# Non-local attention in split float32r: constant setup for the low-part rows and the ones rows, moved between engines

A Trainium2 kernel in raw Bass, reviewed for correctness before it was run.

## The reference

~~~python
import numpy as np
import jax
import jax.numpy as jnp
def _softmax(x, axis=-1):
    return jax.nn.softmax(x, axis=axis)
def _gelu(x):
    return jax.nn.gelu(x, approximate=True)
def _silu(x):
    return jax.nn.silu(x)
def _sigmoid(x):
    return jax.nn.sigmoid(x)
def _layernorm(x, axis=-1, eps=1e-05):
    m = jnp.mean(x, axis=axis, keepdims=True)
    v = jnp.var(x, axis=axis, keepdims=True)
    return (x - m) / jnp.sqrt(v + eps)
def _scatter_add(tgt, idx, src, axis=0):
    return tgt.at[idx].add(src)
def _segment_sum(src, seg, n):
    return jax.ops.segment_sum(src, seg, n)
kernel_name = 'mk_conv_seq_d1_conv_nchw512_r2_c1aab3'
def setup_inputs(seed: int=0):
    np.random.seed(seed)
    _w = jnp.asarray
    def _rec_inputs():
        import jax
        import jax.numpy as jnp
        _gk = jax.random.key(seed)
        x = 7.22e-05 + 1 * jax.random.normal(jax.random.fold_in(_gk, 1), (4, 256, 32, 32), jnp.float32)
        return x
    x = _rec_inputs()
    def _L0_conv_setup():
        import jax, jax.numpy as jnp
        import numpy as np
        C = 256
        CQK = C // 8
        key = jax.random.key(seed)
        ks = jax.random.split(key, 7)
        s = 0.02
        x = jax.random.normal(ks[0], (4, C, 32, 32), dtype=jnp.float32)
        Wq = jax.random.normal(ks[1], (CQK, C), dtype=jnp.float32) * s
        bq = jnp.zeros((CQK,), dtype=jnp.float32)
        Wk = jax.random.normal(ks[2], (CQK, C), dtype=jnp.float32) * s
        bk = jnp.zeros((CQK,), dtype=jnp.float32)
        Wv = jax.random.normal(ks[3], (C, C), dtype=jnp.float32) * s
        bv = jnp.zeros((C,), dtype=jnp.float32)
        return {'x': x, 'Wq': Wq, 'bq': bq, 'Wk': Wk, 'bk': bk, 'Wv': Wv, 'bv': bv}
    _L0_conv_all = _L0_conv_setup()
    _L0_conv_in = {k: v for k, v in _L0_conv_all.items() if k in ('Wq', 'bq', 'Wk', 'bk', 'Wv', 'bv')}
    del _L0_conv_all
    return {'x': x, 'L0_conv_Wq': _L0_conv_in['Wq'], 'L0_conv_bq': _L0_conv_in['bq'], 'L0_conv_Wk': _L0_conv_in['Wk'], 'L0_conv_bk': _L0_conv_in['bk'], 'L0_conv_Wv': _L0_conv_in['Wv'], 'L0_conv_bv': _L0_conv_in['bv']}
def reference(x, L0_conv_Wq, L0_conv_bq, L0_conv_Wk, L0_conv_bk, L0_conv_Wv, L0_conv_bv):
    import jax
    import jax.numpy as jnp
    def _L0_conv_ref(x, Wq, bq, Wk, bk, Wv, bv):
        import jax, jax.numpy as jnp
        import numpy as np
        C = 256
        CQK = C // 8
        B, Cc, W, H = x.shape
        N = W * H
        xf = x.reshape(B, Cc, N)
        q = jnp.einsum('oc,bcn->bon', Wq, xf) + bq[None, :, None]
        k = jnp.einsum('oc,bcn->bon', Wk, xf) + bk[None, :, None]
        v = jnp.einsum('oc,bcn->bon', Wv, xf) + bv[None, :, None]
        scores = jnp.einsum('bqi,bqj->bij', q, k)
        attn = jax.nn.softmax(scores, axis=-1)
        out = jnp.einsum('bcj,bij->bci', v, attn)
        return out.reshape(B, Cc, W, H) + x
    def _gn(v, G=32, eps=1e-05):
        B_, C_, H_, W_ = v.shape
        g = v.reshape(B_, G, C_ // G, H_, W_)
        m = jnp.mean(g, axis=(2, 3, 4), keepdims=True)
        s = jnp.var(g, axis=(2, 3, 4), keepdims=True)
        return ((g - m) / jnp.sqrt(s + eps)).reshape(v.shape)
    def _ln_c(v, eps=1e-06):
        m = jnp.mean(v, axis=1, keepdims=True)
        s = jnp.var(v, axis=1, keepdims=True)
        return (v - m) / jnp.sqrt(s + eps)
    def _ln_t(v, eps=1e-05):
        m = jnp.mean(v, axis=-1, keepdims=True)
        s = jnp.var(v, axis=-1, keepdims=True)
        return (v - m) / jnp.sqrt(s + eps)
    def _to_tokens(v):
        B_, C_, H_, W_ = v.shape
        return v.reshape(B_, C_, H_ * W_).transpose(0, 2, 1)
    def _from_tokens(t, like):
        B_, C_, H_, W_ = like.shape
        return t.transpose(0, 2, 1).reshape(B_, C_, H_, W_)
    x = _L0_conv_ref(x, L0_conv_Wq, L0_conv_bq, L0_conv_Wk, L0_conv_bk, L0_conv_Wv, L0_conv_bv)
    return x
_drawn_inputs = setup_inputs
def setup_inputs(seed=0):
    import zlib
    import numpy as np
    out = dict(_drawn_inputs(seed))
    spreads = {'L0_conv_bq': (0.0, 0.8), 'L0_conv_bk': (0.0, 0.8), 'L0_conv_bv': (0.0, 0.1)}
    factors = {'L0_conv_Wq': 4.268, 'L0_conv_Wk': 4.042, 'L0_conv_Wv': 3.241}
    for name, (base, spread) in spreads.items():
        noise = np.random.default_rng([zlib.crc32(name.encode()), seed]).standard_normal(out[name].shape)
        drawn = base * np.exp(spread * noise) if base else spread * noise
        out[name] = jnp.asarray(drawn.astype(out[name].dtype))
    for name, factor in factors.items():
        out[name] = (out[name] * factor).astype(out[name].dtype)
    return out
~~~

## The kernel before

This version failed with a data race:

~~~text
RaceCondition: Serialization hazard (Pool instruction with Q7 core 2 writing SBUF partitions 96-111 then Pool instruction with Q7 core 0 writing SBUF partitions 96-111): the earlier instruction is Pool instruction #8 and engine Pool is only synchronized with Pool instructions through #4 when the current instruction issues; two Q7 cores both reading, or both writing, the same 16 SBUF partitions at the same time can corrupt data and hang the Pool engine (seen on trn2 hardware). Make the Pool engine wait for the earlier instruction's completion before it issues the current one.
Earlier instruction:
I-184 :  PL Memset out=[dt.float32@lo_rows_set+64:[[1, 64], [1, 1]]] mode=Const constant=1065353216  update:S[consts]++1
Current instruction:
I-185 :  PL Memset out=[dt.float32@ones_set+98304:[[1024, 32], [1, 1024]]] mode=Const constant=1065353216  update:S[consts]++1
~~~

~~~python
from contextlib import ExitStack
import concourse.bass as bass
from concourse import mybir
def nonlocal_attention(nc, x, wqk_t, bias_qk, wv_t, bv, out):
    fp32 = mybir.dt.float32
    fp32r = mybir.dt.float32r
    ALU = mybir.AluOpType
    ACT = mybir.ActivationFunctionType
    AX = mybir.AxisListType
    P = 128
    BATCH, C, N = x.shape
    CQK = C // 8
    CT = C // P
    HALF = N // 2
    JT = N // P
    TH = JT // 2
    PER = 2 * JT
    RING = 4
    SHIFT = 3 * CQK
    K_A = SHIFT
    K_B = SHIFT + 2
    DMA = 16
    HI, LO = 0, 1
    x_v = x.rearrange("b (t p) n -> b p t n", p=P)
    out_v = out.rearrange("b (t p) n -> b p t n", p=P)
    ctx = ExitStack()
    with ctx:
        def sb(name, shape, dt=fp32):
            return ctx.enter_context(nc.sbuf_tensor(name, shape, dt))
        def sem(name):
            return ctx.enter_context(nc.semaphore(name))
        x_sb = sb("x_sb", [P, BATCH, CT, N])
        x_hi = sb("x_hi", [P, CT, N], fp32r)
        x_lo = sb("x_lo", [P, CT, N], fp32r)
        wqk = sb("wqk", [P, CT, P])
        wqk_hi = sb("wqk_hi", [P, CT, P], fp32r)
        wqk_lo = sb("wqk_lo", [P, CT, P], fp32r)
        wv = sb("wv", [P, CT, C])
        wv_hi = sb("wv_hi", [P, CT, C], fp32r)
        wv_lo = sb("wv_lo", [P, CT, C], fp32r)
        bias = sb("bias", [P, 1])
        lo_rows = sb("lo_rows", [P, 1])
        lo_bias = sb("lo_bias", [P, 1])
        bv_sb = sb("bv_sb", [P, CT])
        eye = sb("eye", [P, P])
        eye_r = sb("eye_r", [P, P], fp32r)
        ones = sb("ones", [P, N])
        qk_cut = sb("qk_cut", [P, N])
        qk_parts = sb("qk_parts", [P, N], fp32r)
        q_a = sb("q_a", [P, N], fp32r)
        k_a = sb("k_a", [P, N], fp32r)
        q_b = sb("q_b", [P, N], fp32r)
        k_b = sb("k_b", [P, N], fp32r)
        v_hi = sb("v_hi", [P, JT, C], fp32r)
        v_lo = sb("v_lo", [P, JT, C], fp32r)
        dump = sb("dump", [P, N])
        negmax = sb("negmax", [P, JT])
        rowsum = sb("rowsum", [P, JT])
        logsum = sb("logsum", [P, JT])
        shift = sb("shift", [P, JT])
        shift_parts = sb("shift_parts", [P, JT, 2], fp32r)
        w_full = sb("w_full", [P, RING, HALF])
        w_hi = sb("w_hi", [P, RING, HALF], fp32r)
        w_lo = sb("w_lo", [P, RING, HALF], fp32r)
        o_sb = sb("o_sb", [P, 2, CT, HALF])
        acc = [ctx.enter_context(nc.psum_tensor(f"acc{c}", [P, HALF], fp32)) for c in range(CT)]
        st = [ctx.enter_context(nc.psum_tensor(f"st{i}", [P, HALF], fp32)) for i in range(2)]
        slot = [ctx.enter_context(nc.psum_tensor(f"slot{i}", [P, N], fp32)) for i in range(2)]
        x0_in = [sem("x0_in0"), sem("x0_in1")]
        x_in = sem("x_in")
        wqk_in = sem("wqk_in")
        wv_in = sem("wv_in")
        small_in = sem("small_in")
        consts = sem("consts")
        eye_made = sem("eye_made")
        wcut = sem("wcut")
        wsplit = sem("wsplit")
        x_cut = sem("x_cut")
        x_split = sem("x_split")
        qk_ready = sem("qk_ready")
        qk_cut_done = sem("qk_cut_done")
        qk_split = sem("qk_split")
        a_in = [sem("a_in0"), sem("a_in1")]
        qb_in = [sem("qb_in0"), sem("qb_in1")]
        kb_in = [sem("kb_in0"), sem("kb_in1")]
        scores_ready = sem("scores_ready")
        negmax_ready = sem("negmax_ready")
        rowsum_ready = sem("rowsum_ready")
        logsum_ready = sem("logsum_ready")
        shift_full = sem("shift_full")
        shift_cut = sem("shift_cut")
        shift_ready = sem("shift_ready")
        row_ready = sem("row_ready")
        row_put = sem("row_put")
        v_ready = sem("v_ready")
        v_cut = sem("v_cut")
        v_split = sem("v_split")
        st_ready = sem("st_ready")
        exp_done = sem("exp_done")
        w_cut = sem("w_cut")
        w_split = sem("w_split")
        av_done = sem("av_done")
        acc_read = sem("acc_read")
        out_sent = [sem("out_sent0"), sem("out_sent1")]
        sp_passed = sem("sp_passed")
        pool_passed = sem("pool_passed")
        PRE = RING
        def cols(h):
            return slice(h * HALF, (h + 1) * HALF)
        block = ctx.enter_context(nc.Block())
        @block.sync
        def _(sp):
            sp.dma_start(wqk[:, :, :], wqk_t.rearrange("(t p) m -> p t m", p=P)).then_inc(wqk_in, DMA)
            for h in range(2):
                sp.dma_start(x_sb[:, 0, :, cols(h)], x_v[0, :, :, cols(h)]).then_inc(x0_in[h], DMA)
            sp.dma_start(wv[:, :, :], wv_t.rearrange("(t p) m -> p t m", p=P)).then_inc(wv_in, DMA)
            def stack(dst, row, src_row, h, done):
                sp.dma_start(dst[row * CQK:(row + 1) * CQK, cols(h)].bitcast(fp32),
                             qk_parts[src_row * CQK:(src_row + 1) * CQK, cols(h)].bitcast(fp32)).then_inc(done, DMA)
            def q_stack(dst, h, done):
                for row, src in enumerate((0, 2, 0)):
                    stack(dst, row, src, h, done)
            def k_stack(dst, h, done):
                for row, src in enumerate((1, 1, 3)):
                    stack(dst, row, src, h, done)
            def wait(done, count):
                sp.wait_ge(done, count)
                sp.sem_inc(sp_passed, 1)
            def stacks_a(b, first):
                for h in range(2):
                    wait(qk_split, 2 * b + h + 1)
                    if h == 0 and not first:
                        wait(scores_ready, JT * b)
                    q_stack(q_a, h, a_in[h])
                    k_stack(k_a, h, a_in[h])
            stacks_a(0, True)
            for h in range(2):
                q_stack(q_b, h, qb_in[h])
                k_stack(k_b, h, kb_in[h])
            def send(b, h):
                wait(acc_read, 2 * (2 * b + h) + 2)
                sp.dma_start(out_v[b, :, :, cols(h)], o_sb[:, h, :, :]).then_inc(out_sent[h], DMA)
            with sp.Fori(0, BATCH - 1) as b:
                stacks_a(b + 1, False)
                wait(st_ready, PER * b + JT)
                q_stack(q_b, 0, qb_in[0])
                send(b, 0)
                wait(st_ready, PER * b + JT + TH)
                k_stack(k_b, 0, kb_in[0])
                wait(st_ready, PER * b + PER)
                k_stack(k_b, 1, kb_in[1])
                q_stack(q_b, 1, qb_in[1])
                send(b, 1)
            send(BATCH - 1, 0)
            send(BATCH - 1, 1)
            for h in range(2):
                sp.wait_ge(out_sent[h], DMA * BATCH)
        @block.gpsimd
        def _(pool):
            pool.dma_start(bias[:, :], bias_qk).then_inc(small_in, DMA)
            pool.dma_start(bv_sb[:, :], bv).then_inc(small_in, DMA)
            nc.gpsimd.memset(lo_rows[0:2 * CQK, :], 0.0).then_inc(consts, 1)
            nc.gpsimd.memset(lo_rows[2 * CQK:4 * CQK, :], 1.0).then_inc(consts, 1)
            nc.gpsimd.memset(ones[SHIFT:SHIFT + 32, :], 1.0).then_inc(consts, 1)
            nc.gpsimd.memset(eye[:, :], 0.0).then_inc(eye_made, 1)
            pool.wait_ge(eye_made, 1)
            nc.gpsimd.affine_select(out=eye[:, :], in_=eye[:, :], compare_op=ALU.not_equal, fill=1.0,
                                    base=0, pattern=[[-1, P]], channel_multiplier=1).then_inc(eye_made, 1)
            for b in range(1, BATCH):
                pool.dma_start(x_sb[:, b, :, :], x_v[b]).then_inc(x_in, DMA)
                pool.wait_ge(x_in, DMA * b)
            with pool.Fori(0, BATCH - 1) as b:
                for h in range(2):
                    if h == 0:
                        pool.wait_ge(v_ready, 2 * b + 2)
                        pool.sem_inc(pool_passed, 1)
                    nc.gpsimd.tensor_copy(x_hi[:, :, cols(h)], x_sb[:, b + 1, :, cols(h)]).then_inc(x_cut, 1)
                for h in range(2):
                    pool.wait_ge(x_cut, 2 * b + h + 3)
                    pool.sem_inc(pool_passed, 1)
                    nc.gpsimd.tensor_tensor(x_lo[:, :, cols(h)], x_sb[:, b + 1, :, cols(h)],
                                            x_hi[:, :, cols(h)].bitcast(fp32), ALU.subtract).then_inc(x_split, 1)
        @block.scalar
        def _(act):
            act.preload_act_table_set("natural_log_exp_and_others")
            act.wait_ge(wqk_in, DMA)
            nc.scalar.activation(wqk_hi[:, :, :], wqk[:, :, :], ACT.Copy).then_inc(wcut, 1)
            for h in range(2):
                act.wait_ge(x0_in[h], DMA)
                nc.scalar.activation(x_hi[:, :, cols(h)], x_sb[:, 0, :, cols(h)], ACT.Copy).then_inc(x_cut, 1)
            act.wait_ge(wv_in, DMA)
            nc.scalar.activation(wv_hi[:, :, :], wv[:, :, :], ACT.Copy).then_inc(wcut, 1)
            act.wait_ge(eye_made, 2)
            nc.scalar.activation(eye_r[:, :], eye[:, :], ACT.Copy).then_inc(wcut, 1)
            act.wait_ge(consts, 3)
            nc.scalar.activation(k_b[SHIFT:K_B, :], ones[SHIFT:K_B, :], ACT.Copy).then_inc(wcut, 1)
            def cut_qk(b, h, first):
                act.wait_ge(qk_ready, 2 * b + h + 1)
                if first:
                    act.wait_ge(wsplit, 3)
                nc.scalar.activation(qk_cut[:, cols(h)], slot[h][:, 0:HALF], ACT.Identity,
                                     bias=lo_bias[:, :], scale=lo_rows[:, :]).then_inc(qk_cut_done, 1)
            def sum_exp(T, t):
                act.wait_ge(negmax_ready, T + 1)
                nc.scalar.activation(dump[:, :], slot[(t + 1) % 2 if t < TH else t % 2][:, :], ACT.Exp,
                                     bias=negmax[:, t:t + 1], accum_out=rowsum[:, t:t + 1]).then_inc(rowsum_ready, 1)
            def log_sums(b, h):
                act.wait_ge(rowsum_ready, JT * b + TH * h + TH)
                nc.scalar.activation(logsum[:, TH * h:TH * h + TH], rowsum[:, TH * h:TH * h + TH],
                                     ACT.Ln).then_inc(logsum_ready, 1)
            def put_rows(b, h):
                act.wait_ge(row_ready, 2 * b + h + 1)
                nc.scalar.activation(q_b[SHIFT:K_B, cols(h)], slot[0][0:2, 0:HALF], ACT.Copy).then_inc(row_put, 1)
            def cut_v(b, g, first):
                act.wait_ge(v_ready, 2 * b + g + 1)
                if not first:
                    act.wait_ge(av_done, PRE + PER * (b - 1) + JT + TH * g + TH)
                nc.scalar.activation(v_hi[:, TH * g:TH * g + TH, :],
                                     slot[1][:, :].rearrange("p (j c) -> p j c", c=C), ACT.Copy).then_inc(v_cut, 1)
            def exp(n, j):
                act.wait_ge(st_ready, n + 1)
                act.wait_ge(w_split, n + 1)
                nc.scalar.activation(w_full[:, j % RING, :], st[j % 2][:, :], ACT.Exp).then_inc(exp_done, 1)
            for h in range(2):
                cut_qk(0, h, True)
            for t in range(TH):
                sum_exp(t, t)
            log_sums(0, 0)
            cut_v(0, 0, True)
            put_rows(0, 0)
            cut_v(0, 1, True)
            def unit(b, h, more):
                n = PER * b + JT * h
                nh = 1 - h
                nb = b + h
                scores = more or h == 0
                for j in range(JT):
                    exp(n + j, j)
                    if j < TH and scores:
                        sum_exp(JT * nb + TH * nh + j, TH * nh + j)
                    if j == TH - 1 and scores:
                        log_sums(nb, nh)
                    if h == 0 and more and j in (TH, TH + 1):
                        cut_qk(b + 1, j - TH, False)
                    if h == 1 and more and j == TH + 1:
                        cut_v(b + 1, 0, False)
                    if j == JT - 2 and scores:
                        put_rows(nb, nh)
                    if h == 1 and more and j == JT - 1:
                        cut_v(b + 1, 1, False)
            with act.Fori(0, BATCH - 1) as b:
                unit(b, 0, True)
                unit(b, 1, True)
            unit(BATCH - 1, 0, False)
            unit(BATCH - 1, 1, False)
        @block.vector
        def _(dve):
            dve.sem_inc(w_split, PRE)
            dve.wait_ge(wcut, 1)
            nc.vector.tensor_tensor(wqk_lo[:, :, :], wqk[:, :, :], wqk_hi[:, :, :].bitcast(fp32),
                                    ALU.subtract).then_inc(wsplit, 1)
            for h in range(2):
                dve.wait_ge(x_cut, h + 1)
                nc.vector.tensor_tensor(x_lo[:, :, cols(h)], x_sb[:, 0, :, cols(h)],
                                        x_hi[:, :, cols(h)].bitcast(fp32), ALU.subtract).then_inc(x_split, 1)
            dve.wait_ge(wcut, 2)
            nc.vector.tensor_tensor(wv_lo[:, :, :], wv[:, :, :], wv_hi[:, :, :].bitcast(fp32),
                                    ALU.subtract).then_inc(wsplit, 1)
            dve.wait_ge(small_in, 2 * DMA)
            dve.wait_ge(consts, 2)
            nc.vector.tensor_tensor(lo_bias[:, :], bias[:, :], lo_rows[:, :], ALU.mult).then_inc(wsplit, 1)
            def split_qk(b, h, first):
                dve.wait_ge(qk_cut_done, 2 * b + h + 1)
                if not first:
                    dve.wait_ge(qb_in[h], 3 * DMA * b)
                    dve.wait_ge(kb_in[h], 3 * DMA * b)
                nc.vector.scalar_tensor_tensor(out=qk_parts[:, cols(h)], in0=slot[h][:, 0:HALF], scalar=bias[:, :],
                                               in1=qk_cut[:, cols(h)], op0=ALU.add, op1=ALU.subtract).then_inc(qk_split, 1)
            def row_max(T, t):
                dve.wait_ge(scores_ready, T + 1)
                nc.vector.tensor_reduce(out=negmax[:, t:t + 1], in_=slot[(t + 1) % 2 if t < TH else t % 2][:, :],
                                        op=ALU.max, axis=AX.X, negate=True).then_inc(negmax_ready, 1)
            def shifts(b, h, step):
                part = slice(TH * h, TH * h + TH)
                if step == 0:
                    dve.wait_ge(logsum_ready, 2 * b + h + 1)
                    nc.vector.tensor_tensor(shift[:, part], negmax[:, part], logsum[:, part],
                                            ALU.subtract).then_inc(shift_full, 1)
                elif step == 1:
                    dve.wait_ge(shift_full, 2 * b + h + 1)
                    nc.vector.tensor_copy(shift_parts[:, part, HI], shift[:, part]).then_inc(shift_cut, 1)
                else:
                    dve.wait_ge(shift_cut, 2 * b + h + 1)
                    nc.vector.tensor_tensor(shift_parts[:, part, LO], shift[:, part],
                                            shift_parts[:, part, HI].bitcast(fp32), ALU.subtract).then_inc(shift_ready, 1)
            def split_v(b, g):
                dve.wait_ge(v_cut, 2 * b + g + 1)
                part = slice(TH * g, TH * g + TH)
                nc.vector.tensor_tensor(v_lo[:, part, :], slot[1][:, :].rearrange("p (j c) -> p j c", c=C),
                                        v_hi[:, part, :].bitcast(fp32), ALU.subtract).then_inc(v_split, 1)
            def cut_w(n, j):
                dve.wait_ge(exp_done, n + 1)
                dve.wait_ge(av_done, n + 1)
                nc.vector.tensor_copy(w_hi[:, j % RING, :], w_full[:, j % RING, :]).then_inc(w_cut, 1)
            def split_w(n, j):
                dve.wait_ge(w_cut, n + 1)
                nc.vector.tensor_tensor(w_lo[:, j % RING, :], w_full[:, j % RING, :],
                                        w_hi[:, j % RING, :].bitcast(fp32), ALU.subtract).then_inc(w_split, 1)
            def finish(b, h, c):
                dve.wait_ge(av_done, PRE + PER * b + JT * h + JT)
                if c == 0:
                    dve.wait_ge(out_sent[h], DMA * b)
                nc.vector.scalar_tensor_tensor(out=o_sb[:, h, c, :], in0=acc[c][:, :], scalar=bv_sb[:, c:c + 1],
                                               in1=x_sb[:, b, c, cols(h)], op0=ALU.add, op1=ALU.add).then_inc(acc_read, 1)
            for h in range(2):
                split_qk(0, h, True)
            for t in range(TH):
                row_max(t, t)
            for step in range(3):
                shifts(0, 0, step)
            split_v(0, 0)
            split_v(0, 1)
            def unit(b, h, more):
                n = PER * b + JT * h
                nh = 1 - h
                nb = b + h
                scores = more or h == 0
                for j in range(JT):
                    cut_w(n + j, j)
                    if j < TH and scores:
                        row_max(JT * nb + TH * nh + j, TH * nh + j)
                    split_w(n + j, j)
                    if h == 0 and more and j in (TH, TH + 1):
                        split_qk(b + 1, j - TH, False)
                    if h == 1 and more and j == TH + 1:
                        split_v(b + 1, 0)
                    if TH <= j < TH + 3 and scores:
                        shifts(nb, nh, j - TH)
                for c in range(CT):
                    finish(b, h, c)
                if h == 1 and more:
                    split_v(b + 1, 1)
            with dve.Fori(0, BATCH - 1) as b:
                unit(b, 0, True)
                unit(b, 1, True)
            unit(BATCH - 1, 0, False)
            unit(BATCH - 1, 1, False)
        @block.tensor
        def _(pe):
            pe.sem_inc(av_done, PRE)
            def group(dst, terms):
                for i, (lhs, rhs) in enumerate(terms):
                    last = nc.tensor.matmul(dst, lhs, rhs, start=(i == 0), stop=(i == len(terms) - 1))
                return last
            def project_qk(b, h, first):
                if first:
                    pe.wait_ge(wsplit, 1)
                    pe.wait_ge(x_split, h + 1)
                else:
                    pe.wait_ge(x_split, 2 * b + h + 1)
                    pe.wait_ge(rowsum_ready, JT * (b - 1) + JT - 1 + h)
                terms = [(w[:, c, :], xs[:, c, cols(h)]) for c in range(CT)
                         for w, xs in ((wqk_hi, x_hi), (wqk_lo, x_hi), (wqk_hi, x_lo))]
                group(slot[h][:, 0:HALF], terms).then_inc(qk_ready, 1)
            def scores(T, t):
                dst = slot[(t + 1) % 2 if t < TH else t % 2]
                for h in range(2):
                    last = nc.tensor.matmul(dst[:, cols(h)], q_a[0:K_A, t * P:(t + 1) * P], k_a[0:K_A, cols(h)],
                                            start=True, stop=True)
                last.then_inc(scores_ready, 1)
            def project_v(b, g):
                for jj in range(TH):
                    px = slice((TH * g + jj) * P, (TH * g + jj + 1) * P)
                    terms = [(xs[:, c, px], w[:, c, :]) for c in range(CT)
                             for xs, w in ((x_hi, wv_hi), (x_hi, wv_lo), (x_lo, wv_hi))]
                    last = group(slot[1][:, jj * C:(jj + 1) * C], terms)
                last.then_inc(v_ready, 1)
            def rows(b, h, first):
                pe.wait_ge(shift_ready, 2 * b + h + 1)
                for t in range(TH):
                    last = nc.tensor.matmul(slot[0][0:2, t * P:(t + 1) * P], shift_parts[:, TH * h + t, :], eye_r[:, :],
                                            start=True, stop=True)
                last.then_inc(row_ready, 1)
            def scores_t(b, h, j):
                if j == 0:
                    pe.wait_ge(row_put, 2 * b + h + 1)
                    pe.wait_ge(qb_in[h], 3 * DMA * (b + 1))
                    if h == 0:
                        pe.wait_ge(kb_in[0], 3 * DMA * (b + 1))
                if j == TH and h == 0:
                    pe.wait_ge(kb_in[1], 3 * DMA * (b + 1))
                nc.tensor.matmul(st[j % 2][:, :], k_b[0:K_B, j * P:(j + 1) * P], q_b[0:K_B, cols(h)],
                                 start=True, stop=True).then_inc(st_ready, 1)
            def weigh_v(b, h, j):
                n = PER * b + JT * h + j
                r = j % RING
                if h == 0 and j in (0, TH):
                    pe.wait_ge(v_split, 2 * b + 1 + j // TH)
                pe.wait_ge(w_cut, n + 1)
                for c in range(CT):
                    ch = slice(c * P, (c + 1) * P)
                    for v in (v_hi, v_lo):
                        nc.tensor.matmul(acc[c][:, :], v[:, j, ch], w_hi[:, r, :],
                                         start=(j == 0 and v is v_hi), stop=False)
                pe.wait_ge(w_split, PRE + n + 1)
                for c in range(CT):
                    ch = slice(c * P, (c + 1) * P)
                    last = nc.tensor.matmul(acc[c][:, :], v_hi[:, j, ch], w_lo[:, r, :], start=False, stop=(j == JT - 1))
                last.then_inc(av_done, 1)
            for h in range(2):
                project_qk(0, h, True)
            for h in range(2):
                pe.wait_ge(a_in[h], 6 * DMA)
            pe.wait_ge(qk_split, 2)
            for t in range(TH):
                if t >= 2:
                    pe.wait_ge(rowsum_ready, t - 1)
                scores(t, t)
            pe.wait_ge(wsplit, 2)
            pe.wait_ge(rowsum_ready, TH - 1)
            project_v(0, 0)
            pe.wait_ge(wcut, 4)
            pe.wait_ge(rowsum_ready, TH)
            rows(0, 0, True)
            pe.wait_ge(v_split, 1)
            project_v(0, 1)
            for j in range(2):
                scores_t(0, 0, j)
            def unit(b, h, more):
                n = PER * b + JT * h
                nh = 1 - h
                nb = b + h
                has_scores = more or h == 0
                for j in range(JT):
                    if j < TH and has_scores:
                        T = JT * nb + TH * nh + j
                        if j == 0 and h == 0:
                            pe.wait_ge(row_put, 2 * b + 1)
                        elif j == 1 and h == 0:
                            pe.wait_ge(v_split, 2 * b + 2)
                        elif j == 0:
                            for half in range(2):
                                pe.wait_ge(a_in[half], 6 * DMA * (b + 2))
                            pe.wait_ge(qk_split, 2 * b + 4)
                        elif j == 1:
                            pe.wait_ge(row_put, 2 * b + 2)
                        else:
                            pe.wait_ge(rowsum_ready, T - 1)
                        scores(T, TH * nh + j)
                    if h == 0 and more and j in (TH, TH + 1):
                        project_qk(b + 1, j - TH, False)
                    if h == 1 and more and j == TH:
                        pe.wait_ge(rowsum_ready, JT * (b + 1) + TH - 1)
                        project_v(b + 1, 0)
                    if j == 0:
                        pe.wait_ge(acc_read, 2 * (2 * b + h))
                    weigh_v(b, h, j)
                    if j == JT - 2 and has_scores:
                        if h == 0 and more:
                            pe.wait_ge(qk_split, 2 * b + 3)
                        else:
                            pe.wait_ge(rowsum_ready, JT * nb + TH * nh + (TH if h else TH - 1))
                        rows(nb, nh, False)
                    if h == 1 and more and j == JT - 1:
                        pe.wait_ge(v_split, 2 * b + 3)
                        project_v(b + 1, 1)
                    ahead = j + 2
                    if ahead < JT or has_scores:
                        pe.wait_ge(exp_done, n + j + 1)
                        if ahead < JT:
                            scores_t(b, h, ahead)
                        else:
                            scores_t(nb, nh, ahead - JT)
            with pe.Fori(0, BATCH - 1) as b:
                unit(b, 0, True)
                unit(b, 1, True)
            unit(BATCH - 1, 0, False)
            unit(BATCH - 1, 1, False)
_OUT = (4, 256, 32, 32)
def kernel(x, L0_conv_Wq, L0_conv_bq, L0_conv_Wk, L0_conv_bk, L0_conv_Wv, L0_conv_bv):
    import numpy as np
    import concourse.bacc as bacc
    from concourse.bass_utils import run_bass_kernel_spmd
    x, wq, bq, wk, bk, wv, bv = (np.asarray(a) for a in (
        x, L0_conv_Wq, L0_conv_bq, L0_conv_Wk, L0_conv_bk, L0_conv_Wv, L0_conv_bv))
    images, channels = x.shape[:2]
    arrays = {
        "x": np.ascontiguousarray(x.reshape(images, channels, -1)),
        "wqk_t": np.ascontiguousarray(np.concatenate([wq, wk, wq, wk], axis=0).T),
        "bias_qk": np.ascontiguousarray(np.concatenate([bq, bk, bq, bk])[:, None]),
        "wv_t": np.ascontiguousarray(wv.T),
        "bv": np.ascontiguousarray(bv.reshape(-1, 128).T),
    }
    nc = bacc.Bacc("TRN2", target_bir_lowering=False, num_devices=1)
    args = [nc.dram_tensor(n, a.shape, mybir.dt.from_np(a.dtype), kind="ExternalInput").ap() for n, a in arrays.items()]
    out = nc.dram_tensor("out", arrays["x"].shape, mybir.dt.float32, kind="ExternalOutput").ap()
    nonlocal_attention(nc, *args, out)
    r = run_bass_kernel_spmd(nc, [arrays], core_ids=[0])
    return r.results[0]["out"].reshape(x.shape)
~~~

## The change

The kernel computes q, k and v projections, softmax attention and the residual for four images. Operands are split into a rounded float32r part and a float32r remainder, so that fast matmuls keep near-fp32 accuracy. Raw semaphores pipeline one image's attention with the next image's projections. This version moves the three constant memsets (`lo_rows` twice, `ones` once) from the Pool queue to the start of the Vector queue. Pool's cores then no longer write the same partitions from instructions with different start partitions.

~~~diff
--- before.py
+++ after.py
@@ -158,11 +158,8 @@
         @block.gpsimd
         def _(pool):
             pool.dma_start(bias[:, :], bias_qk).then_inc(small_in, DMA)
             pool.dma_start(bv_sb[:, :], bv).then_inc(small_in, DMA)
-            nc.gpsimd.memset(lo_rows[0:2 * CQK, :], 0.0).then_inc(consts, 1)
-            nc.gpsimd.memset(lo_rows[2 * CQK:4 * CQK, :], 1.0).then_inc(consts, 1)
-            nc.gpsimd.memset(ones[SHIFT:SHIFT + 32, :], 1.0).then_inc(consts, 1)
             nc.gpsimd.memset(eye[:, :], 0.0).then_inc(eye_made, 1)
             pool.wait_ge(eye_made, 1)
             nc.gpsimd.affine_select(out=eye[:, :], in_=eye[:, :], compare_op=ALU.not_equal, fill=1.0,
                                     base=0, pattern=[[-1, P]], channel_multiplier=1).then_inc(eye_made, 1)
@@ -255,8 +252,11 @@
             unit(BATCH - 1, 1, False)
         @block.vector
         def _(dve):
             dve.sem_inc(w_split, PRE)
+            nc.vector.memset(lo_rows[0:2 * CQK, :], 0.0).then_inc(consts, 1)
+            nc.vector.memset(lo_rows[2 * CQK:4 * CQK, :], 1.0).then_inc(consts, 1)
+            nc.vector.memset(ones[SHIFT:SHIFT + 32, :], 1.0).then_inc(consts, 1)
             dve.wait_ge(wcut, 1)
             nc.vector.tensor_tensor(wqk_lo[:, :, :], wqk[:, :, :], wqk_hi[:, :, :].bitcast(fp32),
                                     ALU.subtract).then_inc(wsplit, 1)
             for h in range(2):
~~~

## The check

The check is the build for the chip, then a run in the instruction-level simulator with its race detector on. The run must end, and the outputs must be finite and agree with the reference within bounds. The ways it can end:

A. it passes
B. a data race: two accesses to the same memory (SBUF, PSUM or DRAM) that nothing orders, a PSUM bank conflict among them
C. a semaphore race: a wait that different increments can meet, or an increment or clear that is not ordered with a wait and can change what the wait sees
D. deadlock or hang: instructions wait on each other for ever, whether the build finds the cycle, the simulator stops, or the run times out
E. NaN or inf turns up in an output or on the way
F. wrong values: finite, but they differ from the reference by more than the check allows
G. a read of memory that was never written or still holds another tile's data, or an access out of bounds
H. the build refuses the kernel: no space, an operand or instruction that the hardware rules do not allow, or a check of the builder such as low-precision accumulation
I. the chip stops the program with an error

## The review, before the run

**The change itself.** The remaining Pool compute instructions (eye memset, `affine_select`, the `x_hi` and `x_lo` work) all start at partition 0 and cover 128 partitions. Each core therefore keeps its own 16 partitions, and the reported overlap is gone. `consts` now gets three in-order increments from DVE. ACT waits for 3 before copying `ones[SHIFT:K_B]`, and DVE waits for 2 before `lo_bias`. ACT reads `lo_rows` only after `wsplit` 3. The start partitions 0, 64 and 96 are legal. No wait precedes the memsets, so no startup cycle appears.

**Slots (PSUM).** acc 2, st 2 and slot 4 banks make 8.
- The score tiles alternate slots as 1,0,1,0,0,1,0,1. From the third tile of each half on, `rowsum_ready >= T-1` frees the slot used two tiles back.
- The first tiles wait on `row_put`, `v_split`, or `a_in` with `qk_split`, whichever names the slot's last reader.
- `project_qk(b+1, h)` waits for 8b+7+h, which is exactly the last reader of `slot[h]`.
- `rows` waits for `qk_split` 2b+3 or the matching rowsum count.
- ACT and DVE never share a bank: row_max precedes sum_exp, and cut precedes split.

**Rings.** `w_split` and `av_done` are seeded with 4. `exp(n)` therefore needs split n-4, and `cut_w(n)` needs weigh n-4. `st[j%2]` is rewritten after `exp_done >= n+j+1`. These are safe.

**DMA stacks.** Each `a_in[h]` round is 6×16 = 96; each qb/kb round is 48. `split_qk(b+1,h)` waits for both 48(b+1) counts. The `a_in` reads are covered through PE's earlier waits. `q_a` is overwritten after `scores_ready` 8(b+1), `q_b` half 0 after `st_ready` 16b+8, and `k_b` half 0 after 16b+12. These are safe.

**x, v, output.** Pool overwrites `x_hi` after `v_ready` 2b+2. `cut_v(b+1,g)` waits for `av_done` 16b+16+4g, which is the last use of that half. `o_sb` is guarded by `out_sent`, and `acc` by `acc_read`. No engine order closes a cycle over the three trips and the tail.

**Uninitialised reads.** Only `ones[96:98]` is read, and it is written. The 98 rows of `k_b` and `q_b` are all filled before use.

**Smaller doubt.** `dump` is written by consecutive ACT instructions with no completion wait, but one in-order queue makes that write-after-write benign.

**Least trusted place: the q/k split.** Every other high part is a float32r tensor: `x_hi`, `wqk_hi`, `wv_hi`, `v_hi`, `w_hi`, and the HI column of `shift_parts`. The q/k one is `qk_cut = sb("qk_cut", [P, N])`, which is plain fp32, and it is read without a bitcast.
- On rows 64–127, `lo_rows` is 1 and `lo_bias` equals the bias, so ACT stores fp32(s + bias) unrounded.
- DVE then forms `(slot + bias) - qk_cut` from the same fp32 sum, which is exactly 0. Rows 0–63 subtract 0 and are rounded into `qk_parts`.
- The stacks `(0, 2, 0)` and `(1, 1, 3)` should give q_hi·k_hi + q_lo·k_hi + q_hi·k_lo. With q_lo = k_lo = 0, only q_hi·k_hi is left.

The hi/lo scheme rests on the rounding of the high parts into float32r tensors, and `qk_cut` has none.

Size: q has std about 1.6, k about 1.5, and a score over 32 channels about 13.6. A relative rounding error near 1e-4 per operand gives score errors near 2e-3. Where two keys share the weight, the output moves by up to about 1e-2; its typical size is 1.4.

Both score passes use the same parts, so normalisation holds and the values stay finite. Whether this passes depends on the bound. Paying three matmul terms in the v projection and the weighted sum suggests that single-pass float32r was not accurate enough. No line restores the lost low part.

Chances: A 41, B 5, C 2, D 2, E 1, F 46, G 1, H 1, I 1.
Forecast: F.

## The result

The version failed with a data race.

~~~text
RaceCondition: Single-core race (core 0)
WRITE(dump) without proper synchronization with prior op WRITE(dump) which is Activation instruction #9, but this WRITE is only synchronized with Activation instructions through #8.
Prior Instruction I-255 : ACT Activation wait:S[negmax_ready]>=1 out=[dt.float32@dump_set:[[1024, 128], [1, 1024]], dt.float32@rowsum_set:[[8, 128], [1, 1]]] in=[dt.float32@slot1_set:[[1024, 128], [1, 1024]], dt.float32@negmax_set:[[8, 128], [1, 1]], 1, 0] func=ActivationFunctionType.Exp  update:S[rowsum_ready]++1
Current Instruction I-257 : ACT Activation wait:S[negmax_ready]>=2 out=[dt.float32@dump_set:[[1024, 128], [1, 1024]], dt.float32@rowsum_set+1:[[8, 128], [1, 1]]] in=[dt.float32@slot0_set:[[1024, 128], [1, 1024]], dt.float32@negmax_set+1:[[8, 128], [1, 1]], 1, 0] func=ActivationFunctionType.Exp  update:S[rowsum_ready]++1
~~~

## The repair

A later version passed the same check. Against the failing version:

~~~diff
--- before.py
+++ after.py
@@ -53,7 +53,7 @@
         k_b = sb("k_b", [P, N], fp32r)
         v_hi = sb("v_hi", [P, JT, C], fp32r)
         v_lo = sb("v_lo", [P, JT, C], fp32r)
-        dump = sb("dump", [P, N])
+        dump = sb("dump", [P, 2, N])
         negmax = sb("negmax", [P, JT])
         rowsum = sb("rowsum", [P, JT])
         logsum = sb("logsum", [P, JT])
@@ -199,7 +199,7 @@
                                      bias=lo_bias[:, :], scale=lo_rows[:, :]).then_inc(qk_cut_done, 1)
             def sum_exp(T, t):
                 act.wait_ge(negmax_ready, T + 1)
-                nc.scalar.activation(dump[:, :], slot[(t + 1) % 2 if t < TH else t % 2][:, :], ACT.Exp,
+                nc.scalar.activation(dump[:, t % 2, :], slot[(t + 1) % 2 if t < TH else t % 2][:, :], ACT.Exp,
                                      bias=negmax[:, t:t + 1], accum_out=rowsum[:, t:t + 1]).then_inc(rowsum_ready, 1)
             def log_sums(b, h):
                 act.wait_ge(rowsum_ready, JT * b + TH * h + TH)
~~~

## Which parts matter

Each of these was run through the same check:

- only the part of the repair at lines 56 to 56 (from `dump = sb("dump", [P, N])`) of the failing version: was refused by the build ("AssertionError: activation free size mismatch: AP[0] has 2048 elements per partition, AP[1] has 1024 elements per partition /   line 497, in kernel: nonlocal_attention(nc, *args, out) /   line 180, in nonlocal_attention: @block.scalar")
- only the part of the repair at lines 202 to 202 (from `nc.scalar.activation(dump[:, :], slot[(t + 1) % 2 if t < TH else t % 2`) of the failing version: was refused by the build ("IndexError: too many indices for AP: access pattern is 2-dimensional, but 3 were indexed /   line 497, in kernel: nonlocal_attention(nc, *args, out) /   line 180, in nonlocal_attention: @block.scalar")

## Why

**The fault.** `dump = sb("dump", [P, N])` is one scratch buffer, and every call of `sum_exp` overwrites all of it with `nc.scalar.activation(dump[:, :], ...)`. The only wait inside `sum_exp` is `act.wait_ge(negmax_ready, T + 1)`. It orders the activation after DVE's row maximum, not after ACT's own previous write.

**Which calls.** The two instructions in the message write `rowsum` columns 0 and 1, read `slot1` and `slot0`, and wait for `negmax_ready` 1 and 2. They are the prologue calls `sum_exp(0, 0)` and `sum_exp(1, 1)`.

Before them ACT issues eight activations: `wqk_hi`, two halves of `x_hi`, `wv_hi`, `eye_r`, the ones rows of `k_b`, and two `cut_qk`. That makes `sum_exp(0, 0)` number 9, as the message says.

**What the second call knows.** Follow its wait backwards.
- `negmax_ready` 2 comes from `row_max(1, 1)`, which waits for `scores_ready` 2.
- PE raises that in `scores(1, 1)`. The prologue loop waits on `rowsum_ready` only under `if t >= 2:`, so nothing there waits for ACT's first exp.
- PE did wait for `qk_split` 2, and `split_qk(0, 1, True)` waits for `qk_cut_done` 2, which is ACT number 8.

So the chain reaches number 8 and stops, exactly as reported: "only synchronized with Activation instructions through #8". The second write to the same bytes has no proven order after the first.

The lag goes on. For `t = 2`, PE waits for `rowsum_ready` 1, which covers `sum_exp(0, 0)` but not `sum_exp(1, 1)`. The loop's `pe.wait_ge(rowsum_ready, T - 1)` likewise covers the exp two tiles back. The pipeline is built for a distance of two, which suits the two slots, while `dump` has only one copy.

**The repair.** `dump` becomes `[P, 2, N]` and the write goes to `dump[:, t % 2, :]`. Each half is now reused at distance two.
- Tiles 2 and 3 of the prologue are covered by `rowsum_ready` 1 and 2.
- In the loop, tiles from `j = 2` on use `T - 1`. `JT` is 8, so `T` and `t` have the same parity.
- For `h == 0`, tile `j = 0` waits for `row_put`, which follows `log_sums` and so all four earlier exps of that half. Tile `j = 1` comes later in PE order.
- For `h == 1`, tile `j = 0` follows `project_qk(b + 1, 1, False)`, which waited for `rowsum_ready` 8b + 8.

This truly orders the writes to each half, so it is more than silencing the check. Both lines are needed together. The declaration alone was refused for a free-size mismatch of 2048 against 1024, and the index alone for an `IndexError`. Those two runs show only that the lines belong together; the full repair's pass shows that they suffice.

**What has no part in it.** The three memsets moved to DVE do not touch `dump`, and `sum_exp` is unchanged by that move. The `dump` lines were already in the version before, whose run stopped at the Pool hazard. That it would have shown this race next is not run.

**What stays open.** An alternative with one buffer is to wait for `rowsum_ready` to reach `T` before each exp; it is not run. The pass also does not show whether the low parts of q and k are non-zero. It shows only that the outputs meet the bounds with `qk_cut` as written.

## On a chip

Probably only the checker objects: no line reads `dump`, and the two exps write different `rowsum` columns, so an overlap could spoil only bytes that nobody uses. This rests on the code, and on the Trainium skill's PSUM page, which calls ScalarE's queue strict FIFO; nothing shown ran on a chip.

## The review in hindsight

The review found the exact place and dismissed it: "`dump` is written by consecutive ACT instructions with no completion wait, but one in-order queue makes that write-after-write benign." That may hold for the data, since nothing reads `dump`, but the check includes a race detector. The review assumed without checking that the detector takes queue order as synchronisation. The earlier failure message was a hint, although its hazard lay between two Q7 cores: it objected to two writes on one engine because Pool was "only synchronized with Pool instructions through #4".

The arithmetic was also at hand. The review noted that `rowsum_ready >= T-1` frees the slot "used two tiles back". Setting that distance of two against a `dump` with one copy, and noting that `scores(1, 1)` has no `rowsum_ready` wait, shows the unproven write order before any run.

The forecast F rested on `qk_cut` being plain fp32. The repaired version leaves that line as it was and passes, so that feature did not push the outputs out of bounds. "Whether this passes depends on the bound" was a fair caveat, but the step "suggests that single-pass float32r was not accurate enough" drew a failure from design style, with no bound known.

The accounts of the moved memsets, `consts` and the slots fit the later pass.

## What to carry to other kernels

Give scratch outputs that nobody reads the same treatment as real buffers: here the detector reported two ACT writes to the same bytes because no semaphore chain proved that the first had completed. Compare the reuse distance of each buffer with the distance that the waits guarantee; here the waits guaranteed two tiles and the buffer had one copy. When a change removes the first reported race, look for other same-engine pairs that the earlier stop may have hidden.
